# A change to a kernel

A Trainium2 kernel in raw Bass. Each change is traced through the code before it is run; then its result is given, and at the end why.

## The kernel

This version passes the check below. Parts that the changes do not touch are left out, as marked.

~~~python
from contextlib import ExitStack
import concourse.bass as bass
from concourse import mybir
F32, F32R, F16 = mybir.dt.float32, mybir.dt.float32r, mybir.dt.float16
I32, U32, U8 = mybir.dt.int32, mybir.dt.uint32, mybir.dt.uint8
ACT, ALU, AX = mybir.ActivationFunctionType, mybir.AluOpType, mybir.AxisListType
ds = bass.ds
P = 128
TOP, SEL = 8, 4
THRESH = 0.5
EPS = 1e-5
BIG = 1e30
ROUND = 12582912.0
FAR = 4096.0
def xattn_ffn(nc, x, ctx, ctxT, mask, gateT, w_in, w_out, sim, out):
    T, D = x.shape
    B, M, _ = ctx.shape
    E = gateT.shape[1]
    F2 = w_in.shape[2] // (D // P)
    F = F2 // 2
    FP = w_out.shape[1]
    NT = T // P
    TB = NT // B
    C = D // P
    MT = M // P
    FC = F // FP
    STEPS = T * TOP // P + E
    ROW = D + E
    WI, WO = C * F2, FC * D
    WE = WI + WO
    SCALE = float(D) ** -0.5
# ... lines 32 to 34 left out
    with ExitStack() as stack:
        def sb(name, shape, dt):
            return stack.enter_context(nc.sbuf_tensor(name, shape, dt))
        def ps(name, cols):
            return stack.enter_context(nc.psum_tensor(name, [P, cols], F32))
        def sem(name):
            return stack.enter_context(nc.semaphore(name))
        table = nc.dram_tensor("table", [T, ROW], F32, kind="Internal").ap()
        tt = table.rearrange("(t p) r -> t p r", p=P)
        CONSTS = 9
        x_all = sb("x_all", [P, NT, D], F32)
        raw = sb("raw", [P, 2 * C * M], F32)
        split = sb("split", [P, 4 * C * M], F32R)
# ... lines 48 to 90 left out
        b_r = ps("b_r", 512)
        b_l = ps("b_l", 512)
        const_ready = sem("const_ready")
# ... lines 94 to 142 left out
        K_HI, K_LO, V_HI, V_LO = (split[:, i * C * M:(i + 1) * C * M] for i in range(4))
# ... lines 144 to 152 left out
        S = {n: sem(n) for n in plan_names}
        def chain(eng, name, state={}):
            def step(ins):
                key = id(S[name])
                state[key] = state.get(key, 0) + 1
                ins.then_inc(S[name], 1)
                eng.wait_ge(S[name], state[key])
            return step
# ... lines 161 to 177 left out
        plan = sb("plan", [2, 416], I32)
# ... lines 179 to 191 left out
        idx = sb("idx", [P, STEPS + 8], I32)
        idx_now = sb("idx_now", [P, 4], I32)
        idxf = sb("idxf", [P, STEPS + 8], F32)
        x_flat = x_all[:].rearrange("p t d -> p (t d)")
        xg = [x_flat[:, i * ROW:(i + 1) * ROW] for i in range(2)]
        xT_hi = [pT_hi[:, i * C:(i + 1) * C, :] for i in range(2)]
        xT_lo = [pT_lo[:, i * C:(i + 1) * C, :] for i in range(2)]
        act_g = x_flat[:, 2 * ROW:2 * ROW + F]
        hid = x_flat[:, 2 * ROW + F:2 * ROW + F2]
        hT_hi, hT_lo = qT_hi[:, 0:FC, :], qT_lo[:, 0:FC, :]
        y_sb = [probs[:, i * D:(i + 1) * D] for i in range(2)]
        uniq = x_all[0:E, 0:4, :].rearrange("p a b -> p (a b)")
        scan = x_all[0:E, 4:8, :].rearrange("p a b -> p (a b)")
        ones_w = x_all[0:E, 8:12, :].rearrange("p a b -> p (a b)")
        oh16 = x_all[:, 12:16, :].rearrange("p a b -> p (a b)").bitcast(F16)
        oh_hi = oh16[:, 0:STEPS * TOP].rearrange("p (s k) -> p s k", k=TOP)
        oh_lo = oh16[:, 2048:2048 + P * TOP].rearrange("p (s k) -> p s k", k=TOP)
        y_free = sem("y_free")
        idx_copied = sem("idx_copied")
        gathered = [sem("gathered0"), sem("gathered1")]
        scattered = [sem("scattered0"), sem("scattered1")]
        weights_loaded = sem("weights_loaded")
        weights_hi = sem("weights_hi")
        weights_lo = sem("weights_lo")
# ... lines 216 to 220 left out
        hid_ready = sem("hid_ready")
        h_transposed = sem("h_transposed")
        hT_hi_ready = sem("hT_hi_ready")
        hT_lo_ready = sem("hT_lo_ready")
        down_done = sem("down_done")
        y_ready = sem("y_ready")
        more_at = 400
        def raw_of(par):
            return raw[:, ds(par * WE, WI)], raw[0:FP, ds(par * WE + WI, WO)]
        def split_of(par, part):
            o = par * (2 * WE) + part * WE
            return split[:, ds(o, WI)], split[0:FP, ds(o + WI, WO)]
        def wait_alone(eng, semaphore, value):
            if not isinstance(value, int):
                value = eng.to_reg(value)
            eng.wait_ge(const_ready, CONSTS)
            eng.wait_ge(semaphore, value)
        block = stack.enter_context(nc.Block())
        @block.sync
        def _(sp):
# ... lines 241 to 244 left out
            def load_batch(b, first):
                if not first:
                    wait_alone(sp, k_lo, b)
                    sp.wait_ge(k_loaded, b * 16)
                sp.dma_start(k_raw.rearrange("p (c m) -> p c m", c=C),
                             ctxT[ds(b, 1)].rearrange("a (c p) m -> p (a c) m", p=P)).then_inc(k_loaded, 16)
                if not first:
                    sp.wait_ge(v_lo, b)
                    sp.wait_ge(v_loaded, b * 16)
                sp.dma_start(v_raw.rearrange("p (j d) -> p j d", j=MT),
                             ctx[ds(b, 1)].rearrange("a (j p) d -> p (a j) d", p=P)).then_inc(v_loaded, 16)
            def load_x(t, first):
                if not first:
                    sp.wait_ge(x_loaded, t * 16)
                sp.dma_start(x_all[:, t, :], xt[t]).then_inc(x_loaded, 16)
            def store_tile(t, first):
                ready, stored = t + 1, t * 16
                if not isinstance(t, int):
                    ready, stored = sp.to_reg(ready), sp.to_reg(stored)
                sp.wait_ge(x1_ready, ready)
                if not first:
                    sp.wait_ge(x1_stored, stored)
                sp.dma_start(out[ds(t * P, P), :], x_all[:, t, :]).then_inc(x1_stored, 16)
                sp.wait_ge(xn_ready, t + 1)
                sp.dma_start(table[ds(t * P, P), 0:D], xn[:]).then_inc(xn_stored, 16)
            load_batch(0, True)
            load_x(0, True)
# ... lines 272 to 282 left out
            def load_expert(e):
                i, o = raw_of(e % 2)
                sp.dma_start(i, w_in[ds(e, 1)].rearrange("a p n -> p (a n)")).then_inc(weights_loaded, 16)
                sp.dma_start(o, w_out[ds(e, 1)].rearrange("a p n -> p (a n)")).then_inc(weights_loaded, 16)
            sp.wait_ge(k_lo, B)
            sp.wait_ge(v_lo, B)
            load_expert(0)
            for t in range(NT):
                sp.wait_ge(S["wf_saved"], t + 1)
                if t:
                    sp.wait_ge(S["wf_stored"], 16 * t)
                sp.dma_start(tt[t][:, D:ROW], wf_sb[:, t % 2, :]).then_inc(S["wf_stored"], 16)
            sp.wait_ge(weights_loaded, 32)
            load_expert(1)
            with sp.Fori(1, E // 2) as i:
                for par in range(2):
                    e = 2 * i + par
                    wait_alone(sp, weights_lo, 4 * i + 2 * par - 2 if False else 4 * i + 2 * par - 2)
                    sp.wait_ge(weights_loaded, 32 * (2 * i + par))
                    ri, ro = raw_of(par)
                    sp.dma_start(ri, w_in[ds(e, 1)].rearrange("a p n -> p (a n)")).then_inc(weights_loaded, 16)
                    sp.dma_start(ro, w_out[ds(e, 1)].rearrange("a p n -> p (a n)")).then_inc(weights_loaded, 16)
        @block.gpsimd
        def _(pool):
            g = nc.gpsimd
            g.iota(iota_e[:], pattern=[[1, E]], base=0, channel_multiplier=0, allow_small_or_imprecise_dtypes=True).then_inc(const_ready, 1)
            g.memset(ones[:], 1.0).then_inc(const_ready, 1)
            pool.wait_ge(const_ready, 2)
            g.affine_select(out=ident[:], in_=ones[:], compare_op=ALU.is_equal, fill=0.0, base=0,
                            pattern=[[-1, P]], channel_multiplier=1).then_inc(const_ready, 1)
            g.iota(iota_s[:], pattern=[[1, 200]], base=0, channel_multiplier=0,
                   allow_small_or_imprecise_dtypes=True).then_inc(const_ready, 1)
            g.iota(tok1[:], pattern=[[P, NT]], base=1, channel_multiplier=1,
                   allow_small_or_imprecise_dtypes=True).then_inc(const_ready, 1)
            g.iota(pe_id[:, 0:1], pattern=[[0, 1]], base=0, channel_multiplier=1,
                   allow_small_or_imprecise_dtypes=True).then_inc(const_ready, 1)
            g.affine_select(out=lower[:], in_=ones[0:E, 0:E], compare_op=ALU.is_gt, fill=0.0, base=0,
                            pattern=[[1, E]], channel_multiplier=-1).then_inc(const_ready, 1)
            g.affine_select(out=tri[:], in_=ones[:, 0:TOP * TOP].rearrange("p (a b) -> p a b", a=TOP),
                            compare_op=ALU.is_gt, fill=0.0, base=0,
                            pattern=[[1, TOP], [-1, TOP]], channel_multiplier=0).then_inc(const_ready, 1)
            g.affine_select(out=csel[:], in_=ones[0:E, 0:2], compare_op=ALU.is_ge, fill=0.0, base=E - 1,
                            pattern=[[-1, 2]], channel_multiplier=-1).then_inc(const_ready, 1)
            def gather(s, par):
                g.indirect_dma_start(out=xg[par], out_offset=None, in_=table,
                                     in_offset=bass.IndirectOffsetOnAxis(ap=idx[:, s:s + 1], axis=0),
                                     bounds_check=bound, oob_is_err=False).then_inc(gathered[par], 16)
            g.memset(neg_half[:], -0.5).then_inc(half_ready, 1)
            pool.wait_ge(half_ready, 1)
            for n in range(2 * NT):
                pool.wait_ge(mv_done, n + 1)
                if n:
                    pool.wait_ge(xn_ready if n % 2 == 0 else xq_ready, (n + 1) // 2)
                g.tensor_scalar(var_eps[:], mv[:, 1:2], EPS, None, ALU.add).then_inc(var_done, 1)
                pool.wait_ge(var_done, n + 1)
                g.tensor_tensor(rstd[:], var_eps[:], neg_half[:], ALU.pow).then_inc(rstd_done, 1)
            pool.wait_ge(c12_saved, NT)
            g.iota(iota_hi, pattern=[[1, STEPS], [0, TOP]], base=0, channel_multiplier=0,
                   allow_small_or_imprecise_dtypes=True).then_inc(S["iota_ready"], 1)
            g.iota(iota_lo, pattern=[[1, P], [0, TOP]], base=0, channel_multiplier=0,
                   allow_small_or_imprecise_dtypes=True).then_inc(S["iota_ready"], 1)
            bound = pool.to_reg(T - 1)
            pool.wait_ge(S["idx_ready"], 1)
            pool.wait_ge(S["wf_stored"], 16 * NT)
            pool.wait_ge(xn_stored, 16 * NT)
            pool.wait_ge(x1_stored, 16 * NT)
            gather(0, 0)
            gather(1, 1)
            def pair(i, first):
                for par in range(2):
                    s = 2 * i + par
                    g.tensor_copy(idx_now[:, par:par + 1], idx[:, ds(s + 2, 1)]).then_inc(idx_copied, 1)
                    wait_alone(pool, idx_copied, 4 * i + 2 * par + 1)
                    wait_alone(pool, hid_ready, s + 1)
                    g.indirect_dma_start(out=xg[par], out_offset=None, in_=table,
                                         in_offset=bass.IndirectOffsetOnAxis(ap=idx_now[:, par:par + 1], axis=0),
                                         bounds_check=bound, oob_is_err=False).then_inc(gathered[par], 16)
                    if not first or par:
                        wait_alone(pool, scattered[0], 16 * i + 16 * par)
                    if not first:
                        wait_alone(pool, scattered[1], 16 * i)
                    g.sem_inc(y_free, 1)
                    g.tensor_copy(idx_now[:, 2 + par:3 + par], idx[:, ds(s, 1)]).then_inc(idx_copied, 1)
                    wait_alone(pool, idx_copied, 4 * i + 2 * par + 2)
                    wait_alone(pool, y_ready, s + 1)
                    g.indirect_dma_start(out=out, out_offset=bass.IndirectOffsetOnAxis(ap=idx_now[:, 2 + par:3 + par], axis=0),
                                         in_=y_sb[par], in_offset=None, bounds_check=bound, oob_is_err=False,
                                         compute_op=ALU.add).then_inc(scattered[par], 16)
            pool.wait_ge(S["plan_saved"], 3)
            g.sem_inc(y_free, 1)
            pair(0, True)
            more = pool.value_load(plan[0:1, more_at:more_at + 1], min_val=1, max_val=STEPS // 2 - 1)
            with pool.Fori(1, more + 1) as i:
                pair(i, False)
            for par in range(2):
                pool.wait_ge(scattered[par], 16 * more + 16)
                pool.wait_ge(gathered[par], 16 * more + 32)
        @block.scalar
        def _(act):
            a = nc.scalar
            def split_batch(b, first):
                act.wait_ge(k_loaded, 16 * (b + 1))
                if not first:
                    act.wait_ge(scores_done, TB * b)
                a.copy(K_HI, k_raw).then_inc(k_hi, 1)
                act.wait_ge(v_loaded, 16 * (b + 1))
                if not first:
                    act.wait_ge(readout_done, TB * b)
                a.copy(V_HI, v_raw).then_inc(v_hi, 1)
            def front(t, first):
                act.wait_ge(q_transposed, t + 1)
                if not first:
                    act.wait_ge(scores_done, t)
                a.copy(qT_hi[:].rearrange("p c n -> p (c n)"), b_q[:]).then_inc(qT_hi_ready, 1)
            def softmax(t, first):
                act.wait_ge(neg_max_done, t + 1)
                if not first:
                    act.wait_ge(p_transposed, t)
                a.activation(probs[:], scores[:], ACT.Exp, bias=neg_max[:, 0:1], accum_out=row_sum[:, 0:1]).then_inc(probs_ready, 1)
            def back(t, first):
                act.wait_ge(p_transposed, t + 1)
                if not first:
                    act.wait_ge(readout_done, t)
                a.copy(pT_hi[:].rearrange("p c n -> p (c n)"), b_p[:]).then_inc(pT_hi_ready, 1)
            def router(t, first):
                act.wait_ge(xn_transposed, t + 1)
                if not first:
                    act.wait_ge(logits_done, t)
                a.copy(xnT[:].rearrange("p c n -> p (c n)"), b_r[:]).then_inc(xnT_ready, 1)
                act.wait_ge(r_neg_done, t + 1)
                a.activation(r_exp[:], b_l[:, 0:E], ACT.Exp, bias=r_neg[:, 0:1], accum_out=r_sum[:, 0:1]).then_inc(r_exp_done, 1)
                act.wait_ge(probs_ready, 1)
                act.wait_ge(route_transposed, 2 * t + 2)
                a.copy(w12T[:, ds(t * P, P)], b_l[:, 256:384]).then_inc(w12_saved, 1)
            split_batch(0, True)
            for t in range(NT):
# ... lines 419 to 423 left out
                router(t, t == 0)
            for t in range(NT):
                act.wait_ge(S["look_done"], t + 1)
                if t >= 2:
                    act.wait_ge(S["wf_stored"], 16 * (t - 1))
                a.copy(wf_sb[:, t % 2, :], (b_v, b_r)[t % 2][:, P:P + E]).then_inc(S["wf_saved"], 1)
            def split_hi(par, e1, first):
                act.wait_ge(weights_loaded, 32 * e1)
                (ri, ro), (hi_i, hi_o) = raw_of(par), split_of(par, 0)
                a.copy(hi_i, ri).then_inc(weights_hi, 1)
                a.copy(hi_o, ro).then_inc(weights_hi, 1)
            def xT(s, par):
                act.wait_ge(x_transposed, s + 1)
                a.copy(xT_hi[par].rearrange("p c n -> p (c n)"), b_q[:]).then_inc(xT_hi_ready, 1)
            def silu(s):
                act.wait_ge(gate_up_done, s + 1)
                a.activation(act_g, b_r[:, 0:F], ACT.Silu).then_inc(silu_done, 1)
            def hT(s, first):
                act.wait_ge(h_transposed, s + 1)
                a.copy(hT_hi[0:FP].rearrange("p c n -> p (c n)"), b_v[0:FP, 0:FC * P]).then_inc(hT_hi_ready, 1)
            def y(s, par):
                act.wait_ge(down_done, s + 2)
                act.wait_ge(y_free, s + 1)
                a.copy(y_sb[par], b_s[:, 0:D]).then_inc(y_ready, 1)
            def next_expert(s):
                split_it = act.value_load(plan[1:2, ds(200 + s, 1)], min_val=0, max_val=1)
                with act.If(split_it > 0):
                    e = act.value_load(plan[0:1, ds(s, 1)], min_val=0, max_val=E - 1)
                    act.wait_ge(const_ready, CONSTS)
                    act.wait_ge(down_done, s + 1)
                    act.wait_ge(weights_loaded, 32 * e + 64)
                    par = (e + 1) % 2
                    (ri, ro), (hi_i, hi_o) = raw_of(par), split_of(par, 0)
                    a.copy(hi_i, ri).then_inc(weights_hi, 1)
                    a.copy(hi_o, ro).then_inc(weights_hi, 1)
            split_hi(0, 1, True)
            xT(0, 0)
            xT(1, 1)
            silu(0)
            act.wait_ge(S["plan_saved"], 3)
            next_expert(0)
            more = act.value_load(plan[0:1, more_at:more_at + 1], min_val=1, max_val=STEPS // 2 - 1)
            with act.Fori(0, more) as i:
                for par in range(2):
                    s = 2 * i + par + 1
                    xT(s + 1, par)
                    hT(s - 1 if par else 2 * i, False)
                    silu(s)
                    y(2 * i + par, par)
                    next_expert(s)
            hT(2 * more, False)
            silu(2 * more + 1)
            y(2 * more, 0)
            hT(2 * more + 1, False)
            y(2 * more + 1, 1)
        @block.tensor
        def _(pe):
            m = nc.tensor
            def split_product(o, left, right, n):
                last = None
                for j in range(n):
                    for k, (l, r) in enumerate(((0, 0), (0, 1), (1, 0))):
                        last = m.matmul(o, left[l](j), right[r](j), start=(j == 0 and k == 0), stop=(j == n - 1 and k == 2))
                return last
            def transposes(o, src, n):
                for j in range(n):
                    last = m.transpose(o[:, j * P:(j + 1) * P], src[:, j * P:(j + 1) * P], ident[:])
                return last
            def front(t, b, first):
# ... lines 493 to 500 left out
                for n in range(M // 512):
                    last = split_product(b_s[:, n * 512:(n + 1) * 512],
                                         (lambda j: qT_hi[:, j, :], lambda j: qT_lo[:, j, :]),
                                         (lambda j: kh[:, j, n * 512:(n + 1) * 512], lambda j: kl[:, j, n * 512:(n + 1) * 512]), C)
                last.then_inc(scores_done, 1)
            def back(t, b, first):
                pe.wait_ge(probs_ready, t + 1)
                if not first:
                    pe.wait_ge(pT_lo_ready, t)
                transposes(b_p, probs, MT).then_inc(p_transposed, 1)
                pe.wait_ge(v_lo, b + 1)
                pe.wait_ge(pT_lo_ready, t + 1)
                if not first:
                    pe.wait_ge(x1_ready, t)
                split_product(b_v[:, 0:D], (lambda j: pT_hi[:, j, :], lambda j: pT_lo[:, j, :]),
                              (lambda j: vh[:, j, :], lambda j: vl[:, j, :]), MT).then_inc(readout_done, 1)
# ... lines 517 to 548 left out
            pe.wait_ge(S["map_done"], 2)
            m.transpose(b_r[0:E, 0:P], ir[:], ident[:]).then_inc(S["irT_done"], 1)
            for n in range(T // 512):
                o = (b_s, b_p)[n // 2][0:E, (n % 2) * 512:(n % 2 + 1) * 512]
                m.matmul(o, ir16[:], c12T[:, n * 512:(n + 1) * 512], start=True, stop=True).then_inc(S["cf_done"], 1)
            pe.wait_ge(S["total_done"], 1)
            m.matmul(b_q[0:E, 128:129], lower[:], stepsE[:, 0:1], start=True, stop=True)
            m.matmul(b_q[0:1, 132:133], stepsE[:, 0:1], ones[0:E, 0:1], start=True, stop=True).then_inc(S["bases_done"], 1)
            pe.wait_ge(S["plan_done"], 1)
            m.matmul(b_l[0:2, 0:400], csel[:], cmp[:].rearrange("e a s -> e (a s)"), start=True, stop=True).then_inc(S["bsel2_done"], 1)
            pe.wait_ge(S["irT_saved"], 1)
            pe.wait_ge(S["slots_done"], 1)
            for t in range(NT):
# ... lines 562 to 565 left out
                m.matmul(o[:, 0:P], uniq[:, t * P:(t + 1) * P], irT[:], start=True, stop=True)
                m.matmul(o[:, P:P + E], w12T[:, t * P:(t + 1) * P], ir[:], start=True, stop=True).then_inc(S["ff_done"], 1)
            pe.wait_ge(S["plan_saved"], 3)
            for t in range(NT):
                pe.wait_ge(S["lo_ready"], t + 1)
                for k in range(TOP):
                    last = m.matmul(b_l[:, 0:STEPS], oh_lo[:, :, k], oh_hi[:, :, k],
                                    start=(t == 0 and k == 0), stop=(t == NT - 1 and k == TOP - 1))
                last.then_inc(S["list_done"], 1)
            def x_transpose(s, par, nth):
                pe.wait_ge(xT_lo_ready, s) if nth else None
                pe.wait_ge(gathered[par], nth)
                transposes(b_q, xg[par], C).then_inc(x_transposed, 1)
            def gate_up(s, par):
                e = pe.value_load(plan[0:1, ds(s, 1)], min_val=0, max_val=E - 1)
                pe.wait_ge(weights_lo, 2 * e + 2)
                pe.wait_ge(xT_lo_ready, s + 1)
                wh, wl = split_of(e % 2, 0)[0], split_of(e % 2, 1)[0]
                base = (e % 2) * (2 * WE)
                split_product(b_r[:, 0:F2], (lambda j: xT_hi[par][:, j, :], lambda j: xT_lo[par][:, j, :]),
                              (lambda j: split[:, ds(base + j * F2, F2)], lambda j: split[:, ds(base + WE + j * F2, F2)]), C).then_inc(gate_up_done, 1)
            def h_transpose(s):
                pe.wait_ge(hid_ready, s + 1)
                for j in range(FC):
                    last = m.transpose(b_v[0:FP, j * P:(j + 1) * P], hid[:, j * FP:(j + 1) * FP], ident[:])
                last.then_inc(h_transposed, 1)
            def down(s):
                e = pe.value_load(plan[0:1, ds(s, 1)], min_val=0, max_val=E - 1)
                base = (e % 2) * (2 * WE) + WI
                pe.wait_ge(hT_lo_ready, s + 1)
                pe.wait_ge(y_ready, s)
                split_product(b_s[:, 0:D], (lambda j: hT_hi[0:FP, j, :], lambda j: hT_lo[0:FP, j, :]),
                              (lambda j: split[0:FP, ds(base + j * D, D)], lambda j: split[0:FP, ds(base + WE + j * D, D)]), FC).then_inc(down_done, 1)
            pe.sem_inc(down_done, 1)
            pe.wait_ge(S["idx_ready"], 1)
            pe.wait_ge(gathered[0], 16)
            transposes(b_q, xg[0], C).then_inc(x_transposed, 1)
            pe.wait_ge(gathered[1], 16)
            pe.wait_ge(xT_lo_ready, 1)
            transposes(b_q, xg[1], C).then_inc(x_transposed, 1)
            gate_up(0, 0)
            more = pe.value_load(plan[0:1, more_at:more_at + 1], min_val=1, max_val=STEPS // 2 - 1)
            h_transpose(0)
            with pe.Fori(0, more) as i:
                for par in range(2):
                    s = 2 * i + par + 1
                    pe.wait_ge(gathered[par], 16 * i + 32)
                    pe.wait_ge(xT_lo_ready, 2 * i + par + 2)
                    transposes(b_q, xg[par], C).then_inc(x_transposed, 1)
                    gate_up(s, 1 - par)
                    down(2 * i + par)
# ... lines 617 to 622 left out
        def _(dve):
            v = nc.vector
            def layer_norm(src, dst, n, first, ready, dst_free):
                v.bn_stats(stats[:], src).then_inc(stats_done, 1)
                dve.wait_ge(stats_done, n + 1)
                v.bn_aggr(mv[:], stats[:]).then_inc(mv_done, 1)
                dve.wait_ge(mv_done, n + 1)
                for s_, n_ in dst_free:
                    dve.wait_ge(s_, n_)
                dve.wait_ge(rstd_done, n + 1)
                v.tensor_scalar(dst, src, mv[:, 0:1], rstd[:, 0:1], ALU.subtract, ALU.mult).then_inc(ready, 1)
            def split_batch(b, first):
                dve.wait_ge(k_hi, b + 1)
                v.tensor_tensor(K_LO, k_raw, K_HI, ALU.subtract).then_inc(k_lo, 1)
                dve.wait_ge(v_hi, b + 1)
                v.tensor_tensor(V_LO, v_raw, V_HI, ALU.subtract).then_inc(v_lo, 1)
                if first:
                    dve.wait_ge(small_loaded, 32)
                else:
                    dve.wait_ge(biased, TB * b)
                v.tensor_scalar(mask_bias[:], mask_u8[:, ds(b * M, M)], BIG, -BIG, ALU.mult, ALU.add).then_inc(bias_ready, 1)
            def front(t, b, first):
                dve.wait_ge(x_loaded, 16 * (t + 1))
                layer_norm(x_all[:, t, :], xq[:], 2 * t, first, xq_ready, [] if first else [(q_transposed, t)])
                dve.wait_ge(qT_hi_ready, t + 1)
                v.tensor_tensor(qT_lo[:].rearrange("p c n -> p (c n)"), b_q[:], qT_hi[:].rearrange("p c n -> p (c n)"), ALU.subtract).then_inc(qT_lo_ready, 1)
                dve.wait_ge(scores_done, t + 1)
                dve.wait_ge(bias_ready, b + 1)
                if not first:
                    dve.wait_ge(probs_ready, t)
                v.scalar_tensor_tensor(out=scores[:], in0=b_s[:], scalar=SCALE, in1=mask_bias[:], op0=ALU.mult, op1=ALU.add).then_inc(biased, 1)
                dve.wait_ge(biased, t + 1)
                v.tensor_reduce(neg_max[:], scores[:], AX.X, ALU.max, negate=True).then_inc(neg_max_done, 1)
# ... lines 656 to 760 left out
            v.tensor_scalar(plan[0:1, 0:200], b_l[0:1, 0:200], -1.0, None, ALU.add).then_inc(S["plan_saved"], 1)
            v.tensor_copy(plan[:, 200:400], b_l[0:2, 200:400]).then_inc(S["plan_saved"], 1)
            step(v.tensor_scalar(reroute[0:1, 0:1], b_q[0:1, 132:133], 0.5, 0.25, ALU.mult, ALU.add))
            step(v.tensor_scalar(reroute[0:1, 1:2], reroute[0:1, 0:1], ROUND, -ROUND, ALU.add, ALU.add))
            v.tensor_scalar(plan[0:1, more_at:more_at + 1], reroute[0:1, 1:2], -1.0, None, ALU.add).then_inc(S["plan_saved"], 1)
            for t in range(NT):
                dve.wait_ge(S["ff_done"], t + 1)
                ff = (b_v, b_r)[t % 2][:, 0:P].unsqueeze(1).broadcast_to([P, SEL, P])
                v.tensor_tensor(lookm[:].rearrange("p k h e -> p k (h e)"), chosen[:, t].rearrange("p k h e -> p k (h e)"), ff, ALU.mult).then_inc(S["look_done"], 1)
                dve.wait_ge(S["look_done"], t + 1)
                v.tensor_reduce(slots[:, t * TOP:(t + 1) * TOP], lookm[:].rearrange("p k h e -> p (k h) e"), AX.X, ALU.add).then_inc(S["g_ready"], 1)
                dve.wait_ge(S["g_ready"], t + 1)
            s3 = slots[:].rearrange("p (t k) -> p t k", k=TOP)
# ... lines 774 to 782 left out
            for t in range(NT):
                k8 = slice(t * TOP, (t + 1) * TOP)
                if t:
                    dve.wait_ge(S["list_done"], t)
                v.tensor_tensor(oh_hi, iota_hi, hi16[:, k8].unsqueeze(1).broadcast_to([P, STEPS, TOP]), ALU.is_equal).then_inc(S["hi_ready"], 1)
                step(v.tensor_tensor(oh_lo, iota_lo, lo16[:, k8].unsqueeze(1).broadcast_to([P, P, TOP]), ALU.is_equal))
                dve.wait_ge(S["hi_ready"], t + 1)
                v.tensor_scalar(oh_lo, oh_lo, tok1[:, t:t + 1], None, ALU.mult).then_inc(S["lo_ready"], 1)
            step(v.memset(idxf[:], FAR))
            dve.wait_ge(S["list_done"], NT)
            step(v.tensor_scalar(idxf[:, 0:STEPS], b_l[:, 0:STEPS], 0.0, FAR, ALU.is_equal, ALU.mult))
            step(v.tensor_tensor(idxf[:, 0:STEPS], idxf[:, 0:STEPS], b_l[:, 0:STEPS], ALU.add))
            v.tensor_scalar(idx[:], idxf[:], -1.0, None, ALU.add).then_inc(S["idx_ready"], 1)
            def split_lo(par):
                (ri, ro), (hi_i, hi_o), (lo_i, lo_o) = raw_of(par), split_of(par, 0), split_of(par, 1)
                v.tensor_tensor(lo_i, ri, hi_i, ALU.subtract).then_inc(weights_lo, 1)
                v.tensor_tensor(lo_o, ro, hi_o, ALU.subtract).then_inc(weights_lo, 1)
            def xT(s, par):
                dve.wait_ge(xT_hi_ready, s + 1)
                v.tensor_tensor(xT_lo[par].rearrange("p c n -> p (c n)"), b_q[:], xT_hi[par].rearrange("p c n -> p (c n)"), ALU.subtract).then_inc(xT_lo_ready, 1)
            def hidden(s, par):
                e = dve.value_load(plan[0:1, ds(s, 1)], min_val=0, max_val=E - 1)
                dve.wait_ge(silu_done, s + 1)
                v.scalar_tensor_tensor(out=hid, in0=act_g, scalar=xg[par][:, ds(e + D, 1)], in1=b_r[:, F:F2], op0=ALU.mult, op1=ALU.mult).then_inc(hid_ready, 1)
            def hT(s):
                dve.wait_ge(hT_hi_ready, s + 1)
                v.tensor_tensor(hT_lo[0:FP].rearrange("p c n -> p (c n)"), b_v[0:FP, 0:FC * P], hT_hi[0:FP].rearrange("p c n -> p (c n)"), ALU.subtract).then_inc(hT_lo_ready, 1)
            def next_expert(s):
                split_it = dve.value_load(plan[1:2, ds(200 + s, 1)], min_val=0, max_val=1)
                with dve.If(split_it > 0):
                    e = dve.value_load(plan[0:1, ds(s, 1)], min_val=0, max_val=E - 1)
                    dve.wait_ge(weights_hi, 2 * e + 4)
                    split_lo((e + 1) % 2)
            dve.wait_ge(weights_hi, 2)
            split_lo(0)
            xT(0, 0)
            xT(1, 1)
            hidden(0, 0)
            next_expert(0)
            more = dve.value_load(plan[0:1, more_at:more_at + 1], min_val=1, max_val=STEPS // 2 - 1)
            with dve.Fori(0, more) as i:
                for par in range(2):
                    s = 2 * i + par + 1
                    xT(s + 1, par)
                    hT(2 * i + par)
                    hidden(s, 1 - par)
                    next_expert(s)
            hT(2 * more)
            hidden(2 * more + 1, 1)
            hT(2 * more + 1)
_INS = ["x", "ctx", "ctxT", "mask", "gateT", "w_in", "w_out", "sim"]
def kernel(x, ctx_2048, mask_BxS2_bk0, L0_ffn_gate_weight, L0_ffn_gate_up_proj, L0_ffn_down_proj, L0_ffn_similarity):
    import numpy as np
    import concourse.bacc as bacc
    from concourse.bass_utils import run_bass_kernel_spmd
    def con(a):
        return np.ascontiguousarray(a)
    x, ctx = np.asarray(x), np.asarray(ctx_2048)
    up, down = np.asarray(L0_ffn_gate_up_proj), np.asarray(L0_ffn_down_proj)
    E, F2, D = up.shape
    F = down.shape[2]
# ... lines 844 to 854 left out
    args = [nc.dram_tensor(n, arrays[n].shape, mybir.dt.from_np(arrays[n].dtype), kind="ExternalInput").ap() for n in _INS]
    out = nc.dram_tensor("out", list(arrays["x"].shape), F32, kind="ExternalOutput").ap()
# ... lines 857 to 860 left out
~~~

## The check

Each version is built for the chip and then run in the instruction-level simulator with its race detector on. The run must end, and the outputs must be finite and agree with the reference within bounds. A version can fail by a data race, a semaphore race, a deadlock, NaN or inf, wrong values, a read of memory that it has not written, or a refusal by the build. The simulator fills memory that was never written with NaN and refuses most reads of bytes that still belong to an earlier tile.

## Change 1, to the kernel above

~~~diff
--- before.py
+++ after.py
@@ -196,6 +196,7 @@
         xg = [x_flat[:, i * ROW:(i + 1) * ROW] for i in range(2)]
         xT_hi = [pT_hi[:, i * C:(i + 1) * C, :] for i in range(2)]
         xT_lo = [pT_lo[:, i * C:(i + 1) * C, :] for i in range(2)]
+        w_row = [x_flat[:, 2 * ROW + F2 + i * E:2 * ROW + F2 + (i + 1) * E] for i in range(2)]
         act_g = x_flat[:, 2 * ROW:2 * ROW + F]
         hid = x_flat[:, 2 * ROW + F:2 * ROW + F2]
         hT_hi, hT_lo = qT_hi[:, 0:FC, :], qT_lo[:, 0:FC, :]
@@ -206,7 +207,7 @@
         oh16 = x_all[:, 12:16, :].rearrange("p a b -> p (a b)").bitcast(F16)
         oh_hi = oh16[:, 0:STEPS * TOP].rearrange("p (s k) -> p s k", k=TOP)
         oh_lo = oh16[:, 2048:2048 + P * TOP].rearrange("p (s k) -> p s k", k=TOP)
-        y_free = sem("y_free")
+        w_kept = sem("w_kept")
         idx_copied = sem("idx_copied")
         gathered = [sem("gathered0"), sem("gathered1")]
         scattered = [sem("scattered0"), sem("scattered1")]
@@ -227,9 +228,12 @@
         more_at = 400
         def raw_of(par):
             return raw[:, ds(par * WE, WI)], raw[0:FP, ds(par * WE + WI, WO)]
-        def split_of(par, part):
-            o = par * (2 * WE) + part * WE
-            return split[:, ds(o, WI)], split[0:FP, ds(o + WI, WO)]
+        def pieces(buf, part):
+            o = buf * (2 * WE) + part * WE
+            return (split[:, ds(o, WI // 2)], split[:, ds(o + WI // 2, WI // 2)], split[0:FP, ds(o + WI, WO)])
+        def raw_pieces(par):
+            o = par * WE
+            return (raw[:, ds(o, WI // 2)], raw[:, ds(o + WI // 2, WI // 2)], raw[0:FP, ds(o + WI, WO)])
         def wait_alone(eng, semaphore, value):
             if not isinstance(value, int):
                 value = eng.to_reg(value)
@@ -297,7 +301,7 @@
             with sp.Fori(1, E // 2) as i:
                 for par in range(2):
                     e = 2 * i + par
-                    wait_alone(sp, weights_lo, 4 * i + 2 * par - 2 if False else 4 * i + 2 * par - 2)
+                    wait_alone(sp, weights_lo, 6 * i + 3 * par - 3)
                     sp.wait_ge(weights_loaded, 32 * (2 * i + par))
                     ri, ro = raw_of(par)
                     sp.dma_start(ri, w_in[ds(e, 1)].rearrange("a p n -> p (a n)")).then_inc(weights_loaded, 16)
@@ -348,35 +352,42 @@
             pool.wait_ge(x1_stored, 16 * NT)
             gather(0, 0)
             gather(1, 1)
-            def pair(i, first):
-                for par in range(2):
-                    s = 2 * i + par
-                    g.tensor_copy(idx_now[:, par:par + 1], idx[:, ds(s + 2, 1)]).then_inc(idx_copied, 1)
-                    wait_alone(pool, idx_copied, 4 * i + 2 * par + 1)
-                    wait_alone(pool, hid_ready, s + 1)
-                    g.indirect_dma_start(out=xg[par], out_offset=None, in_=table,
-                                         in_offset=bass.IndirectOffsetOnAxis(ap=idx_now[:, par:par + 1], axis=0),
-                                         bounds_check=bound, oob_is_err=False).then_inc(gathered[par], 16)
-                    if not first or par:
+            pool.wait_ge(w_kept, 1)
+            gather(2, 0)
+            def step_of(i, par, peeled):
+                s = 2 * i + par
+                wait_alone(pool, w_kept, s + 2)
+                g.tensor_copy(idx_now[:, 1 - par:2 - par], idx[:, ds(s + 3, 1)]).then_inc(idx_copied, 1)
+                wait_alone(pool, idx_copied, 4 * i + 2 * par + 1)
+                g.indirect_dma_start(out=xg[1 - par], out_offset=None, in_=table,
+                                     in_offset=bass.IndirectOffsetOnAxis(ap=idx_now[:, 1 - par:2 - par], axis=0),
+                                     bounds_check=bound, oob_is_err=False).then_inc(gathered[1 - par], 16)
+                if not peeled:
+                    wait_alone(pool, scattered[par], 16 * i)
+                g.tensor_copy(idx_now[:, 2 + par:3 + par], idx[:, ds(s, 1)]).then_inc(idx_copied, 1)
+                if peeled and par:
+                    pool.wait_ge(scattered[0], 16)
+                if not peeled:
+                    first = pool.value_load(plan[0:1, ds(200 + s, 1)], min_val=0, max_val=1)
+                    with pool.If(first > 0):
                         wait_alone(pool, scattered[0], 16 * i + 16 * par)
-                    if not first:
                         wait_alone(pool, scattered[1], 16 * i)
-                    g.sem_inc(y_free, 1)
-                    g.tensor_copy(idx_now[:, 2 + par:3 + par], idx[:, ds(s, 1)]).then_inc(idx_copied, 1)
-                    wait_alone(pool, idx_copied, 4 * i + 2 * par + 2)
-                    wait_alone(pool, y_ready, s + 1)
-                    g.indirect_dma_start(out=out, out_offset=bass.IndirectOffsetOnAxis(ap=idx_now[:, 2 + par:3 + par], axis=0),
-                                         in_=y_sb[par], in_offset=None, bounds_check=bound, oob_is_err=False,
-                                         compute_op=ALU.add).then_inc(scattered[par], 16)
+                wait_alone(pool, idx_copied, 4 * i + 2 * par + 2)
+                wait_alone(pool, y_ready, s + 1)
+                g.indirect_dma_start(out=out, out_offset=bass.IndirectOffsetOnAxis(ap=idx_now[:, 2 + par:3 + par], axis=0),
+                                     in_=y_sb[par], in_offset=None, bounds_check=bound, oob_is_err=False,
+                                     compute_op=ALU.add).then_inc(scattered[par], 16)
             pool.wait_ge(S["plan_saved"], 3)
-            g.sem_inc(y_free, 1)
-            pair(0, True)
+            step_of(0, 0, True)
+            step_of(0, 1, True)
             more = pool.value_load(plan[0:1, more_at:more_at + 1], min_val=1, max_val=STEPS // 2 - 1)
             with pool.Fori(1, more + 1) as i:
-                pair(i, False)
-            for par in range(2):
-                pool.wait_ge(scattered[par], 16 * more + 16)
-                pool.wait_ge(gathered[par], 16 * more + 32)
+                for par in range(2):
+                    step_of(i, par, False)
+            pool.wait_ge(scattered[0], 16 * more + 16)
+            pool.wait_ge(scattered[1], 16 * more + 16)
+            pool.wait_ge(gathered[0], 16 * more + 32)
+            pool.wait_ge(gathered[1], 16 * more + 48)
         @block.scalar
         def _(act):
             a = nc.scalar
@@ -427,55 +438,62 @@
                 if t >= 2:
                     act.wait_ge(S["wf_stored"], 16 * (t - 1))
                 a.copy(wf_sb[:, t % 2, :], (b_v, b_r)[t % 2][:, P:P + E]).then_inc(S["wf_saved"], 1)
-            def split_hi(par, e1, first):
-                act.wait_ge(weights_loaded, 32 * e1)
-                (ri, ro), (hi_i, hi_o) = raw_of(par), split_of(par, 0)
-                a.copy(hi_i, ri).then_inc(weights_hi, 1)
-                a.copy(hi_o, ro).then_inc(weights_hi, 1)
             def xT(s, par):
                 act.wait_ge(x_transposed, s + 1)
                 a.copy(xT_hi[par].rearrange("p c n -> p (c n)"), b_q[:]).then_inc(xT_hi_ready, 1)
             def silu(s):
                 act.wait_ge(gate_up_done, s + 1)
                 a.activation(act_g, b_r[:, 0:F], ACT.Silu).then_inc(silu_done, 1)
-            def hT(s, first):
+            def hT(s):
                 act.wait_ge(h_transposed, s + 1)
                 a.copy(hT_hi[0:FP].rearrange("p c n -> p (c n)"), b_v[0:FP, 0:FC * P]).then_inc(hT_hi_ready, 1)
-            def y(s, par):
-                act.wait_ge(down_done, s + 2)
-                act.wait_ge(y_free, s + 1)
+            def y(s, par, need):
+                act.wait_ge(down_done, s + 3)
+                if need is not None:
+                    act.wait_ge(scattered[par], need)
                 a.copy(y_sb[par], b_s[:, 0:D]).then_inc(y_ready, 1)
-            def next_expert(s):
+            def step_of(s, i, par, need):
                 split_it = act.value_load(plan[1:2, ds(200 + s, 1)], min_val=0, max_val=1)
+                def tile(piece):
+                    hT(s - 1 if isinstance(s, int) else 2 * i + par)
+                    xT(s + 1, par)
+                    piece(0)
+                    silu(s)
+                    piece(1)
+                    y(s - 1 if isinstance(s, int) else 2 * i + par, par, need)
+                    piece(2)
                 with act.If(split_it > 0):
-                    e = act.value_load(plan[0:1, ds(s, 1)], min_val=0, max_val=E - 1)
-                    act.wait_ge(const_ready, CONSTS)
-                    act.wait_ge(down_done, s + 1)
-                    act.wait_ge(weights_loaded, 32 * e + 64)
-                    par = (e + 1) % 2
-                    (ri, ro), (hi_i, hi_o) = raw_of(par), split_of(par, 0)
-                    a.copy(hi_i, ri).then_inc(weights_hi, 1)
-                    a.copy(hi_o, ro).then_inc(weights_hi, 1)
-            split_hi(0, 1, True)
+                    e = act.value_load(plan[0:1, ds(s, 1)], min_val=0, max_val=E - 2)
+                    hi, src = pieces((e + 1) % 3, 0), raw_pieces((e + 1) % 2)
+                    def piece(j):
+                        if j == 0:
+                            wait_alone(act, down_done, s + 1)
+                            wait_alone(act, weights_loaded, 32 * e + 64)
+                        a.copy(hi[j], src[j]).then_inc(weights_hi, 1)
+                    tile(piece)
+                with act.Else():
+                    tile(lambda j: None)
+            act.wait_ge(weights_loaded, 32)
+            for j in range(3):
+                a.copy(pieces(0, 0)[j], raw_pieces(0)[j]).then_inc(weights_hi, 1)
             xT(0, 0)
+            act.wait_ge(S["plan_saved"], 3)
+            act.wait_ge(weights_loaded, 64)
             xT(1, 1)
+            for j in range(3):
+                a.copy(pieces(1, 0)[j], raw_pieces(1)[j]).then_inc(weights_hi, 1)
             silu(0)
-            act.wait_ge(S["plan_saved"], 3)
-            next_expert(0)
+            step_of(1, 0, 0, None)
+            step_of(2, 0, 1, None)
             more = act.value_load(plan[0:1, more_at:more_at + 1], min_val=1, max_val=STEPS // 2 - 1)
-            with act.Fori(0, more) as i:
+            with act.Fori(1, more) as i:
                 for par in range(2):
-                    s = 2 * i + par + 1
-                    xT(s + 1, par)
-                    hT(s - 1 if par else 2 * i, False)
-                    silu(s)
-                    y(2 * i + par, par)
-                    next_expert(s)
-            hT(2 * more, False)
+                    step_of(2 * i + par + 1, i, par, 16 * i)
+            hT(2 * more)
             silu(2 * more + 1)
-            y(2 * more, 0)
-            hT(2 * more + 1, False)
-            y(2 * more + 1, 1)
+            y(2 * more, 0, 16 * more)
+            hT(2 * more + 1)
+            y(2 * more + 1, 1, 16 * more)
         @block.tensor
         def _(pe):
             m = nc.tensor
@@ -578,10 +596,9 @@
                 transposes(b_q, xg[par], C).then_inc(x_transposed, 1)
             def gate_up(s, par):
                 e = pe.value_load(plan[0:1, ds(s, 1)], min_val=0, max_val=E - 1)
-                pe.wait_ge(weights_lo, 2 * e + 2)
+                pe.wait_ge(weights_lo, 3 * e + 3)
                 pe.wait_ge(xT_lo_ready, s + 1)
-                wh, wl = split_of(e % 2, 0)[0], split_of(e % 2, 1)[0]
-                base = (e % 2) * (2 * WE)
+                base = (e % 3) * (2 * WE)
                 split_product(b_r[:, 0:F2], (lambda j: xT_hi[par][:, j, :], lambda j: xT_lo[par][:, j, :]),
                               (lambda j: split[:, ds(base + j * F2, F2)], lambda j: split[:, ds(base + WE + j * F2, F2)]), C).then_inc(gate_up_done, 1)
             def h_transpose(s):
@@ -591,12 +608,12 @@
                 last.then_inc(h_transposed, 1)
             def down(s):
                 e = pe.value_load(plan[0:1, ds(s, 1)], min_val=0, max_val=E - 1)
-                base = (e % 2) * (2 * WE) + WI
+                base = (e % 3) * (2 * WE) + WI
                 pe.wait_ge(hT_lo_ready, s + 1)
                 pe.wait_ge(y_ready, s)
                 split_product(b_s[:, 0:D], (lambda j: hT_hi[0:FP, j, :], lambda j: hT_lo[0:FP, j, :]),
                               (lambda j: split[0:FP, ds(base + j * D, D)], lambda j: split[0:FP, ds(base + WE + j * D, D)]), FC).then_inc(down_done, 1)
-            pe.sem_inc(down_done, 1)
+            pe.sem_inc(down_done, 2)
             pe.wait_ge(S["idx_ready"], 1)
             pe.wait_ge(gathered[0], 16)
             transposes(b_q, xg[0], C).then_inc(x_transposed, 1)
@@ -793,40 +810,49 @@
             step(v.tensor_scalar(idxf[:, 0:STEPS], b_l[:, 0:STEPS], 0.0, FAR, ALU.is_equal, ALU.mult))
             step(v.tensor_tensor(idxf[:, 0:STEPS], idxf[:, 0:STEPS], b_l[:, 0:STEPS], ALU.add))
             v.tensor_scalar(idx[:], idxf[:], -1.0, None, ALU.add).then_inc(S["idx_ready"], 1)
-            def split_lo(par):
-                (ri, ro), (hi_i, hi_o), (lo_i, lo_o) = raw_of(par), split_of(par, 0), split_of(par, 1)
-                v.tensor_tensor(lo_i, ri, hi_i, ALU.subtract).then_inc(weights_lo, 1)
-                v.tensor_tensor(lo_o, ro, hi_o, ALU.subtract).then_inc(weights_lo, 1)
             def xT(s, par):
                 dve.wait_ge(xT_hi_ready, s + 1)
                 v.tensor_tensor(xT_lo[par].rearrange("p c n -> p (c n)"), b_q[:], xT_hi[par].rearrange("p c n -> p (c n)"), ALU.subtract).then_inc(xT_lo_ready, 1)
+                v.tensor_copy(w_row[par], xg[par][:, D:ROW]).then_inc(w_kept, 1)
             def hidden(s, par):
                 e = dve.value_load(plan[0:1, ds(s, 1)], min_val=0, max_val=E - 1)
+                dve.wait_ge(w_kept, s + 1)
                 dve.wait_ge(silu_done, s + 1)
-                v.scalar_tensor_tensor(out=hid, in0=act_g, scalar=xg[par][:, ds(e + D, 1)], in1=b_r[:, F:F2], op0=ALU.mult, op1=ALU.mult).then_inc(hid_ready, 1)
+                v.scalar_tensor_tensor(out=hid, in0=act_g, scalar=w_row[par][:, ds(e, 1)], in1=b_r[:, F:F2], op0=ALU.mult, op1=ALU.mult).then_inc(hid_ready, 1)
             def hT(s):
                 dve.wait_ge(hT_hi_ready, s + 1)
                 v.tensor_tensor(hT_lo[0:FP].rearrange("p c n -> p (c n)"), b_v[0:FP, 0:FC * P], hT_hi[0:FP].rearrange("p c n -> p (c n)"), ALU.subtract).then_inc(hT_lo_ready, 1)
-            def next_expert(s):
+            def step_of(s, i, par):
                 split_it = dve.value_load(plan[1:2, ds(200 + s, 1)], min_val=0, max_val=1)
+                def tile(piece):
+                    hT(2 * i + par)
+                    xT(s + 1, par)
+                    piece(0)
+                    hidden(s, 1 - par)
+                    piece(1)
+                    piece(2)
                 with dve.If(split_it > 0):
-                    e = dve.value_load(plan[0:1, ds(s, 1)], min_val=0, max_val=E - 1)
-                    dve.wait_ge(weights_hi, 2 * e + 4)
-                    split_lo((e + 1) % 2)
-            dve.wait_ge(weights_hi, 2)
-            split_lo(0)
+                    e = dve.value_load(plan[0:1, ds(s, 1)], min_val=0, max_val=E - 2)
+                    lo, hi, src = pieces((e + 1) % 3, 1), pieces((e + 1) % 3, 0), raw_pieces((e + 1) % 2)
+                    def piece(j):
+                        wait_alone(dve, weights_hi, 3 * e + 4 + j)
+                        v.tensor_tensor(lo[j], src[j], hi[j], ALU.subtract).then_inc(weights_lo, 1)
+                    tile(piece)
+                with dve.Else():
+                    tile(lambda j: None)
+            for j in range(3):
+                dve.wait_ge(weights_hi, j + 1)
+                v.tensor_tensor(pieces(0, 1)[j], raw_pieces(0)[j], pieces(0, 0)[j], ALU.subtract).then_inc(weights_lo, 1)
             xT(0, 0)
             xT(1, 1)
+            for j in range(3):
+                dve.wait_ge(weights_hi, j + 4)
+                v.tensor_tensor(pieces(1, 1)[j], raw_pieces(1)[j], pieces(1, 0)[j], ALU.subtract).then_inc(weights_lo, 1)
             hidden(0, 0)
-            next_expert(0)
             more = dve.value_load(plan[0:1, more_at:more_at + 1], min_val=1, max_val=STEPS // 2 - 1)
             with dve.Fori(0, more) as i:
                 for par in range(2):
-                    s = 2 * i + par + 1
-                    xT(s + 1, par)
-                    hT(2 * i + par)
-                    hidden(s, 1 - par)
-                    next_expert(s)
+                    step_of(2 * i + par + 1, i, par)
             hT(2 * more)
             hidden(2 * more + 1, 1)
             hT(2 * more + 1)
~~~

### Trace

1. The hunks in order:
 - `w_row`: two views of `x_flat`, E floats each, starting at `2 * ROW + F2`.
 - `y_free` is dropped and `w_kept` is added.
 - `split_of` becomes `pieces(buf, part)`, three pieces and buffers of `2 * WE` in `split`. `raw_pieces` is added.
 - SP: the weight wait becomes `6 * i + 3 * par - 3` on `weights_lo`.
 - Pool: a third gather up front, then `step_of`, which gathers tile s+3 into `xg[1 - par]`. The scatter waits are relaxed, and of the closing waits the one on `gathered[1]` has a new target.
 - ACT: `step_of` with If/Else, expert 1 split up front, `y` waits on `scattered`.
 - PE: `e % 3` bases, `weights_lo` at `3 * e + 3`, and `down_done` is pre-incremented by 2.
 - DVE: `xT` copies the weight row and increments `w_kept`. `hidden` reads `w_row`. `step_of` is split in three pieces.

2. Sizes. `x_all[:, 12:16]` and `uniq` of four D rows for T columns suggest T=2048, D=512, NT=16, C=4. `STEPS + 8` and the 200-wide plan suggest E=64, STEPS=192, ROW=576. `w_row` ends at 1152 + F2 + 128. With F2 at most 512 (one bank of `b_r`), that is at most 1792, inside slots 0 to 3, beyond `hid` and clear of `oh16` at 6144. Earlier contents (x1 tiles, `uniq`) are finished, because the first `w_row` write follows gather 0, which waited `x1_stored` and `idx_ready`.

3. Does the third buffer fit in `split`? It needs 6*WE within 4*C*M. With M=1024 that is 16384 floats. F=192, FP=96 gives WE=2560 and 15360, which fits. F=256 would give 18432, which does not. F is set outside the printed lines, so this stays undecided and carries some risk.

4. Is buffer (e+1)%3 free when ACT writes it? It held expert e-2. At s, the first tile of e, expert e-2's tiles are at most s-2. `wait_alone(act, down_done, s + 1)` with 2 pre-incremented means s-1 downs, tiles 0..s-2. That is exactly enough. `y` with `down_done, s + 3` means down(s) finished. Both agree.

5. Raw buffers. SP loading expert X=2i+par waits `weights_lo` >= 3X-3, so experts 0..X-2 are fully subtracted. For X=2 the value is 3, for X=3 it is 6. ACT's `32 * e + 64` covers expert e+1. DVE's `3 * e + 4 + j` is piece j of expert e+1. `gate_up`'s `3 * e + 3` covers expert e. These counts match.

6. Flags. `csel` column 1 keeps experts p <= E-2, so ACT and DVE (row 1) do not split beyond E-1. Could Pool miss the ordering wait for the last expert's first scatter? Pool loads `plan[0:1, ds(200 + s, 1)]`, row 0, which column 0 of `csel` fills for all experts. The wait is present there too.

7. Are scatters of one expert allowed to overlap? Step s waits `scattered[par]` 16*i, covering s-2, so s-1 may be in flight. Tiles of one expert should hold distinct tokens, and a new expert's first tile waits for both parities. The accumulate targets are then disjoint rows. Whether the detector resolves indirect rows is not visible. The Trainium skill's DMA page warns that accumulates on the same bytes need the earlier semaphore, and here same rows occur only across experts.

8. Is `w_row[par]` overwritten too soon? `xT(s+1, par)` overwrites the row of tile s-1, which `hidden(s-1)` read earlier on DVE. Between the two, DVE's `hT(s-1)` waits `hT_hi_ready`, which ACT gives only after PE's h transpose of tile s-1 has waited `hid_ready`, and `hidden` waits `w_kept, s + 1` for its own read. `idx_now[:, 1 - par]` is rewritten after `w_kept` s+2, which implies the gather of tile s+1 that used it has landed. `y_sb[par]` waits for i scatters of that parity. All of these are ordered.

9. Gathers into a used buffer. Pool step s gathers s+3 into the slot of tile s+1, after `wait_alone(pool, w_kept, s + 2)`. The (s+2)th increment is the copy of tile s+1, after its transpose. At s=0 the value 2 comes from DVE's `xT(1, 1)`. At s=1 the value 3 comes from `xT(2, 0)` in DVE's first trip. At s=100 the value 102 comes from `xT(101, ...)`. The buffer reuse is safe.

10. What about the last trip? `w_kept` is incremented only in DVE `xT`. DVE calls `xT(0, 0)`, `xT(1, 1)`, then in `dve.Fori(0, more)` two calls per trip, tiles 2..2*more+1. The total is 2*more+2, and the tail has only `hT`, `hidden`, `hT`.
 Pool runs `pool.Fori(1, more + 1)`, whose last step has i=more, par=1, s=2*more+1. It waits `w_kept` >= 2*more+3. With more=1, DVE gives 4 and Pool needs 5. With more=95, DVE gives 192 and Pool needs 193. The value is never reached.
 The step at s=2*more needs 2*more+2 and passes. Pool therefore stops before the final scatter.

11. A second check of the end: gathers on `gathered[0]` are tiles 0 and 2 plus one per par=1 step, more+1 of them, total 16*more+48. On `gathered[1]` they are tile 1 plus more+1, total 16*more+32. The closing lines are `pool.wait_ge(gathered[0], 16 * more + 32)` and `pool.wait_ge(gathered[1], 16 * more + 48)`. The second exceeds its total by 16. Even without step 10, this wait would never be met.

12. Could an earlier cycle stop the run? In a middle step ACT takes hT(s-1), xT(s+1), piece 0, silu(s), piece 1, y(s-1), piece 2. PE takes transposes of s+1, gate_up(s), down(s-1), and its h transpose lies in left-out lines. DVE takes hT(s-1), xT(s+1), piece 0, hidden(s), pieces 1 and 2. DVE piece 2 waits for ACT after y(s-1), which needs down(s-1). That needs `hT_lo` of s-1, already issued, and `y_ready` s-1. No cycle appears. SP needs only earlier experts' `weights_lo`. At the start, `xT(1, 1)` on ACT needs DVE's `xT(0, 0)`, which needs only `weights_hi` 3, already given.

13. Weighing. Two Pool waits exceed the total of their increments on every schedule, and `w_kept` at the last step is met first. The possible competitors are the space in `split` and a conservative view of overlapping scatters, and neither is shown by the printed lines. The forecast is that the run hangs at Pool's last step.

Verdict before the run: it deadlocks (chance of passing: 3 in 100).

### Result

The version deadlocked.

~~~text
DeadlockException: Deadlock detected!
simulate(): machine quiescent with 5 timeline(s) still parked — deadlock:
  The program has branches, so an instruction said to be still to come may never run.
  Core 0: PL is stuck at I-5551 (FusedRegOps, just before kernel.py:360): w_kept (Sem183) is 160 and must be >= 161. Everything found on this core that adds to it has run; DVE I-5448 (TensorCopy, kernel.py:816) is the last in program order.
  Core 0: DVE is stuck at I-5518 (EventSemaphore, just after kernel.py:824): barrier_Pool_Activation_PE_DVE_SP_release (Sem97) is 0 and must be >= 1. PL I-5523 (EventSemaphore) would add 4, but comes 30 instructions after I-5551, where PL is stuck.
  Core 0: SP is stuck at I-5520 (EventSemaphore): barrier_Pool_Activation_PE_DVE_SP_release (Sem97) is 0 and must be >= 1. PL I-5523 (EventSemaphore) would add 4, but comes 30 instructions after I-5551, where PL is stuck.
  Core 0: ACT is stuck at I-5514 (EventSemaphore, just after kernel.py:454): barrier_Pool_Activation_PE_DVE_SP_release (Sem97) is 0 and must be >= 1. PL I-5523 (EventSemaphore) would add 4, but comes 30 instructions after I-5551, where PL is stuck.
  Core 0: PE is stuck at I-5516 (EventSemaphore, just after kernel.py:504): barrier_Pool_Activation_PE_DVE_SP_release (Sem97) is 0 and must be >= 1. PL I-5523 (EventSemaphore) would add 4, but comes 30 instructions after I-5551, where PL is stuck.
~~~

## Trying a fix

Step 10 found this fault: `w_kept` stops at 160 = 2*more+2, so `more` is 79, and Pool's s=159 asks for 161. Step 11's `gathered[1]` total also stands. Omitting the last prefetch, rather than adding an increment, avoids an unordered overwrite of `xg[0]`.

~~~diff
--- before.py
+++ after.py
@@ -355,12 +355,13 @@
             pool.wait_ge(w_kept, 1)
             gather(2, 0)
-            def step_of(i, par, peeled):
+            def step_of(i, par, peeled, last=False):
                 s = 2 * i + par
-                wait_alone(pool, w_kept, s + 2)
-                g.tensor_copy(idx_now[:, 1 - par:2 - par], idx[:, ds(s + 3, 1)]).then_inc(idx_copied, 1)
-                wait_alone(pool, idx_copied, 4 * i + 2 * par + 1)
-                g.indirect_dma_start(out=xg[1 - par], out_offset=None, in_=table,
-                                     in_offset=bass.IndirectOffsetOnAxis(ap=idx_now[:, 1 - par:2 - par], axis=0),
-                                     bounds_check=bound, oob_is_err=False).then_inc(gathered[1 - par], 16)
+                if not last:
+                    wait_alone(pool, w_kept, s + 2)
+                    g.tensor_copy(idx_now[:, 1 - par:2 - par], idx[:, ds(s + 3, 1)]).then_inc(idx_copied, 1)
+                    wait_alone(pool, idx_copied, 4 * i + 2 * par + 1)
+                    g.indirect_dma_start(out=xg[1 - par], out_offset=None, in_=table,
+                                         in_offset=bass.IndirectOffsetOnAxis(ap=idx_now[:, 1 - par:2 - par], axis=0),
+                                         bounds_check=bound, oob_is_err=False).then_inc(gathered[1 - par], 16)
                 if not peeled:
                     wait_alone(pool, scattered[par], 16 * i)
@@ -373,5 +374,5 @@
                         wait_alone(pool, scattered[0], 16 * i + 16 * par)
                         wait_alone(pool, scattered[1], 16 * i)
-                wait_alone(pool, idx_copied, 4 * i + 2 * par + 2)
+                wait_alone(pool, idx_copied, 4 * i + 2 * par + (1 if last else 2))
                 wait_alone(pool, y_ready, s + 1)
                 g.indirect_dma_start(out=out, out_offset=bass.IndirectOffsetOnAxis(ap=idx_now[:, 2 + par:3 + par], axis=0),
@@ -382,11 +383,13 @@
             step_of(0, 1, True)
             more = pool.value_load(plan[0:1, more_at:more_at + 1], min_val=1, max_val=STEPS // 2 - 1)
-            with pool.Fori(1, more + 1) as i:
+            with pool.Fori(1, more) as i:
                 for par in range(2):
                     step_of(i, par, False)
+            step_of(more, 0, False)
+            step_of(more, 1, False, True)
             pool.wait_ge(scattered[0], 16 * more + 16)
             pool.wait_ge(scattered[1], 16 * more + 16)
             pool.wait_ge(gathered[0], 16 * more + 32)
-            pool.wait_ge(gathered[1], 16 * more + 48)
+            pool.wait_ge(gathered[1], 16 * more + 32)
         @block.scalar
         def _(act):
~~~

The last `w_kept` wait is now 2*more+2, which DVE supplies. Skipping one index copy makes the last `idx_copied` total 4*more+3, matching the new wait; both `gathered` totals become 16*more+32. The peeled steps add register expressions and an If outside the loop. The main remaining risk is a race hidden by the hang, but the rest of the ordering recounts correctly. Chance of passing: 80 in 100.

The patched version passed the check.

The run confirms that the patched version ends and passes; it was not run on a chip, and no hunk ran alone. The patch cures the fault, giving up only the last prefetch, tile 2*more+4, which nobody reads. The "unordered overwrite" would likely write no rows, since those indices come from `FAR` and are out of bounds.

## Why change 1 failed

A wait can be met only if its target is within the total of the semaphore's increments on the paths that run; this comes from the code's arithmetic. Before the change Pool waited for `hid_ready` at s+1, at most 2*more+2, and `hidden` supplies exactly that many. The Trainium skill's page on debugging hangs lists unsatisfiable semaphore waits as a cause of hangs, so a chip would hang too (not run).

The trace in hindsight. Step 10 decided it, and the message bears out its count. Step 11's second fault recounts correctly: `gathered[1]` totals 16*more+32 against a wait of 16*more+48. The failing run stopped before reaching it. The patched version waits for 16*more+32, its exact total.

Step 12 is false twice. "needs only `weights_hi` 3" omits `dve.wait_ge(xT_hi_ready, s + 1)`, which ACT's `xT(0, 0)` meets. "SP needs only earlier experts' `weights_lo`" omits `weights_loaded` and `const_ready`. Neither makes a cycle.

Steps 2 and 3 guessed shapes, and step 12 leaned on left-out PE lines. The passing run settles step 3's space doubt and, for the simulator only, step 7's overlapping scatters.

To carry over. When a change moves a wait to another semaphore or alters its target or its increments, compare the largest target, often the last trip's, with the increments that can run before it. A prefetch moved one tile further ahead is one such case; there, recount the closing waits per buffer too.
